# A change to a kernel

A Trainium2 kernel in Tile for eight cores. Each change is traced through the code before it is run; then its result is given, and at the end why.

## The inputs

From the reference program:

~~~python
kernel_name = 'mk_decoder_postln_d1_seqx_r4_db32fb'
~~~

The reference program's inputs, by name, type and shape, before any split over the cores:

~~~text
x: bfloat16 [8, 256, 256]
ctx_1024: bfloat16 [8, 120, 256]
L0_attn_Wq: bfloat16 [256, 1024]
L0_attn_Wk: bfloat16 [256, 1024]
L0_attn_Wv: bfloat16 [256, 1024]
L0_attn_Wo: bfloat16 [1024, 256]
L0_attn_bo: bfloat16 [256]
L0_xattn_Wq: bfloat16 [256, 256]
L0_xattn_Wk: bfloat16 [256, 256]
L0_xattn_Wv: bfloat16 [256, 256]
L0_xattn_gru_wih: bfloat16 [768, 256]
L0_xattn_gru_whh: bfloat16 [768, 256]
L0_xattn_gru_bih: bfloat16 [768]
L0_xattn_gru_bhh: bfloat16 [768]
L0_xattn_slot_norm_w: bfloat16 [256]
L0_xattn_input_norm_w: bfloat16 [256]
L0_ffn_gate_w: bfloat16 [256, 8]
L0_ffn_gate_b: bfloat16 [8]
L0_ffn_sh_w1: bfloat16 [256, 1024]
L0_ffn_sh_b1: bfloat16 [1024]
L0_ffn_sh_w2: bfloat16 [1024, 256]
L0_ffn_sh_b2: bfloat16 [256]
L0_ffn_ew1: bfloat16 [8, 256, 1024]
L0_ffn_eb1: bfloat16 [8, 1024]
L0_ffn_ew2: bfloat16 [8, 1024, 256]
L0_ffn_eb2: bfloat16 [8, 256]
~~~

## The kernel

This version passes the check below. Lines that stand in the diff are not repeated here, as marked.

~~~python
import numpy as np
import ml_dtypes
import concourse.bass as bass
import concourse.tile as tile
from concourse import mybir
BF = mybir.dt.bfloat16
F32 = mybir.dt.float32
ACT = mybir.ActivationFunctionType
ALU = mybir.AluOpType
AX = mybir.AxisListType
B8 = ("core_a", "core_b", "hbm")
# ... lines 12 to 35 stand in the diff
        tc.sbuf_pool(name="r", bufs=2) as rp,
        tc.psum_pool(name="ps", bufs=8) as pp,
# ... lines 38 to 100 stand in the diff
            b = wp.tile([128, 8, 256], BF, name=f"w2_{e}")
            sa = ins["L0_ffn_sh_w1"][:, :] if e == 0 else ins["L0_ffn_ew1"][e - 1]
            sb = ins["L0_ffn_sh_w2"][:, :] if e == 0 else ins["L0_ffn_ew2"][e - 1]
            SY.dma_start(out=a[:], in_=sa.rearrange("(c p) n -> p c n", p=128))
# ... lines 105 to 271 stand in the diff
            pst = bank()
            for c in range(2):
                V.tensor_copy(yb[:, c, :], y[:, c, :])
                S.activation(sq[:, c, :], y[:, c, :], ACT.Square)
            for k, src in enumerate((yb, sq)):
                for c in range(2):
                    T.matmul(pst[:, k * 256:(k + 1) * 256], mean1, src[:, c, :], start=(c == 0), stop=(c == 1))
            mu2 = tp.tile([128, 256], F32, name="mu2")
            S.activation(mu2[:], pst[:, 0:256], ACT.Square)
            rstd = tp.tile([128, 256], F32, name="rstd")
            V.tensor_tensor(rstd[:], pst[:, 256:512], mu2[:], ALU.subtract)
            rsqrt(rstd[:], rstd[:], epsL)
            xo = wp.tile([128, 2, 256], F32, name=name)
            xb = wp.tile([128, 2, 256], BF, name=name + "b")
# ... lines 286 to 379 stand in the diff
        pl = bank()
# ... lines 381 to 387 stand in the diff
        lg = tp.tile([128, 2, 8], F32, name="lg")
        V.tensor_copy(lg[:].rearrange("p t e -> p (t e)"), pl[:, 0:16])
        top = tp.tile([128, 2, 8], F32, name="top")
        hm = tp.tile([128, 2], F32, name="hm")
        th = tp.tile([128, 2, 8], F32, name="th")
        den = tp.tile([128, 2, 8], F32, name="den")
        zt = tp.tile([128, 2], F32, name="zt")
        s12 = tp.tile([128, 2], F32, name="s12")
        wgt = wp.tile([128, 2, 8], F32, name="wgt")
        for t in range(2):
            V.max(top[:, t, :], lg[:, t, :])
            V.tensor_scalar(hm[:, t:t + 1], top[:, t, 0:1], -0.5, None, ALU.mult)
            S.activation(th[:, t, :], lg[:, t, :], ACT.Tanh, bias=hm[:, t:t + 1], scale=0.5)
        V.tensor_scalar(den[:], th[:], -1.0, 1.0, ALU.mult, ALU.add)
        V.reciprocal(den[:], den[:])
        V.scalar_tensor_tensor(th[:], th[:], 1.0, den[:], ALU.add, ALU.mult)
        V.tensor_reduce(zt[:], th[:], AX.X, ALU.add)
        for t in range(2):
            V.scalar_tensor_tensor(den[:, t, :], lg[:, t, :], top[:, t, 1:2], th[:, t, :], ALU.is_ge, ALU.mult)
        V.tensor_reduce(s12[:], den[:], AX.X, ALU.add)
        V.scalar_tensor_tensor(s12[:], zt[:], 1e-9, s12[:], ALU.mult, ALU.add)
# ... lines 409 to 419 stand in the diff
            be = 64 if e == 0 else 8 * (e - 1)
            for i2 in range(4):
                ps = bank()
                for u in range(2):
                    ic = 2 * i2 + u
                    for c in range(2):
                        T.matmul(ps[:, u * 256:(u + 1) * 256], w1s[e][:, c, ic * 128:(ic + 1) * 128], x2b[:, c, :], start=(c == 0), stop=(c == 1))
                for u in range(2):
                    ic = 2 * i2 + u
                    S.activation(hT[:, ic, :], ps[:, u * 256:(u + 1) * 256], ACT.Gelu_apprx_tanh, bias=b1[:, be + ic:be + ic + 1])
            py = bank()
            for t in range(2):
                o = py[:, t * 256:(t + 1) * 256]
                ts_ = slice(t * 128, (t + 1) * 128)
                if e == 0:
                    for c in range(2):
# ... lines 436 to 442 stand in the diff
                o = py[:, t * 256:(t + 1) * 256]
                if e == 0:
                    V.tensor_copy(acc[:, t, :], o)
                else:
                    V.scalar_tensor_tensor(acc[:, t, :], o, wgt[:, t, e - 1:e], acc[:, t, :], ALU.mult, ALU.add)
        mine = wp.tile([128, 2, 256], BF, name="mine")
        for t in range(2):
            st6 = rp.tile([128, 6], F32, name="st6")
            mv = rp.tile([128, 2], F32, name="mv")
            V.bn_stats(st6[:], acc[:, t, :])
            V.bn_aggr(mv[:], st6[:])
            rsqrt(mv[:, 1:2], mv[:, 1:2], epsL)
            V.tensor_scalar(mine[:, t, :], acc[:, t, :], mv[:, 0:1], mv[:, 1:2], ALU.subtract, ALU.mult)
        every = wp.tile([128, 8, 2, 256], BF, name="every")
        with tc.collective(replica_groups=[list(range(8))], shared_outs=[every[:]], sems=1) as cc:
            (recv,) = cc.sems
            cc.remote_dma_broadcast_einops(every[:].rearrange("p r c d -> p r (c d)"), mine[:].rearrange("p c d -> p (c d)"), remote_sem=recv, repeat="R p f -> S p R f")
            cc.wait_inc(recv, 16, acquire=[every[:]])
        for t in range(2):
            eng = (SY, S)[t]
            eng.dma_start(out=out[:, t * 128:(t + 1) * 128, :].rearrange("r p d -> p r d"), in_=every[:, :, t, :])
~~~

## The check

Each version is built for the chip and then run in the instruction-level simulator with its race detector on. The run must end, and the outputs must be finite and agree with the reference within bounds. A version can fail by a data race, a semaphore race, a deadlock, NaN or inf, wrong values, a read of memory that it has not written, or a refusal by the build. The simulator fills memory that was never written with NaN and refuses most reads of bytes that still belong to an earlier tile. Tile gives a tile its slot at its first write; tiles of one tag take their slots in the order in which the code first writes them, while other ready work may be reordered; a deadlock over slots is found when the kernel is built.

## Change 1, to the kernel above

~~~diff
--- before.py
+++ after.py
@@ -12,24 +12,26 @@
 def input_shard_spec():
     return {"x": (B8, None, None), "ctx_1024": (B8, None, None)}
 def _consts():
-    c = np.zeros((128, 1152), np.float32)
+    c = np.zeros((128, 641), np.float32)
     c[:, 0:128] = np.eye(128)
     i = np.arange(128)
     c[:, 128:256] = np.where(i[None, :] > i[:, None], -1e9, 0.0)
     c[:, 256:264] = -1.0 * ((i[:, None] % 64) == np.arange(8)[None, :])
     c[:, 384:512] = 1.0 / 256
-    c[:, 512:640] = 1.0
     hi = np.float32(ml_dtypes.bfloat16(1e-6))
     lo = np.float32(ml_dtypes.bfloat16(np.float32(1e-6) - hi))
-    c[120, 640:768] = hi
-    c[121, 640:768] = lo
-    c[120:122, 768:1024] = 1.0
-    c[:, 1024:1152] = 2.0 * np.eye(128)
+    c[120, 640] = hi
+    c[121, 640] = lo
+    c[:, 512:640] = 2.0 * np.eye(128)
     return c.astype(ml_dtypes.bfloat16)
 def kernel(tc, ins, outs):
     nc = tc.nc
     out = outs[0]
     V, S, T, G, SY = nc.vector, nc.scalar, nc.tensor, nc.gpsimd, nc.sync
+    PE, EACT, EDVE, EPOOL = mybir.EngineType.PE, mybir.EngineType.Activation, mybir.EngineType.DVE, mybir.EngineType.Pool
+    LNEXP = "natural_log_exp_and_others"
+    EXPT = "exp_and_others"
+    GELU = "gelu_apprx_tanh_and_others"
     with (
         tc.sbuf_pool(name="w", bufs=1) as wp,
         tc.sbuf_pool(name="t", bufs=1) as tp,
@@ -38,63 +40,84 @@
     ):
         def bank(dt=F32):
             return pp.tile([128, 512] if dt == F32 else [128, 1024], dt, tag="bank", name="bank")
+        x_tok = wp.tile([128, 2, 256], BF, name="x_tok")
+        SY.dma_start(out=x_tok[:], in_=ins["x"][0].rearrange("(c p) d -> p c d", p=128))
+        ctab = nc.inline_tensor(_consts(), name="ctab")
+        cst = wp.tile([128, 640], BF, name="cst")
+        SY.dma_start(out=cst[:, 0:384], in_=ctab[:, 0:384])
+        ident = cst[:, 0:128]
+        maskS = cst[:, 128:256]
+        sel8 = cst[:, 256:264]
+        mean1 = cst[:, 384:512]
+        ident2 = cst[:, 512:640]
+        S.preload_act_table_set(LNEXP)
         eps = wp.tile([128, 2], F32, name="eps")
         V.memset(eps[:, 0:1], 1e-5)
         V.memset(eps[:, 1:2], 1e-6)
         epsL, epsR = eps[:, 0:1], eps[:, 1:2]
-        LNEXP = "natural_log_exp_and_others"
-        S.preload_act_table_set(LNEXP)
         def rsqrt(o, i, e, scale=1.0):
             S.activation(o, i, ACT.Ln, bias=e, scale=scale)
             S.activation(o, o, ACT.Exp, scale=-0.5)
-        x_tok = wp.tile([128, 2, 256], BF, name="x_tok")
-        SY.dma_start(out=x_tok[:], in_=ins["x"][0].rearrange("(c p) d -> p c d", p=128))
-        ctab = nc.inline_tensor(_consts(), name="ctab")
-        cst = wp.tile([128, 1152], BF, name="cst")
-        S.dma_start(out=cst[:], in_=ctab[:, :])
-        ident = cst[:, 0:128]
-        ident2 = cst[:, 1024:1152]
-        maskS = cst[:, 128:256]
-        sel8 = cst[:, 256:264]
-        mean1 = cst[:, 384:512]
-        ones128 = cst[:, 512:640]
-        def load_kxn(name, rows, cols, eng):
-            t = wp.tile([128, rows // 128, cols], BF, name=name.replace("L0_", ""))
-            eng.dma_start(out=t[:], in_=ins[name][:, :].rearrange("(c p) n -> p c n", p=128))
+        def wtile(name, rows, cols):
+            return wp.tile([128, rows // 128, cols], BF, name=name.replace("L0_", ""))
+        def kxn(name):
+            return ins[name][:, :].rearrange("(c p) n -> p c n", p=128)
+        wq = wtile("L0_attn_Wq", 256, 1024)
+        wk = wtile("L0_attn_Wk", 256, 1024)
+        wv = wtile("L0_attn_Wv", 256, 1024)
+        for g in range(4):
+            cs = slice(g * 256, (g + 1) * 256)
+            SY.dma_start(out=wq[:, :, cs], in_=kxn("L0_attn_Wq")[:, :, cs])
+            SY.dma_start(out=wk[:, :, cs], in_=kxn("L0_attn_Wk")[:, :, cs])
+            if g == 1:
+                SY.dma_start(out=cst[:, 384:640], in_=ctab[:, 384:640])
+            if g % 2 == 1:
+                cs = slice((g // 2) * 512, (g // 2 + 1) * 512)
+                SY.dma_start(out=wv[:, :, cs], in_=kxn("L0_attn_Wv")[:, :, cs])
+        ctx = wp.tile([128, 256], BF, name="ctx")
+        SY.dma_start(out=ctx[0:120, :], in_=ins["ctx_1024"][0])
+        def load(name, rows, cols):
+            t = wtile(name, rows, cols)
+            SY.dma_start(out=t[:], in_=kxn(name))
             return t
-        wq = load_kxn("L0_attn_Wq", 256, 1024, SY)
-        wk = load_kxn("L0_attn_Wk", 256, 1024, S)
-        wv = load_kxn("L0_attn_Wv", 256, 1024, SY)
-        ctx = wp.tile([128, 256], BF, name="ctx")
-        S.dma_start(out=ctx[0:120, :], in_=ins["ctx_1024"][0])
-        wih = load_kxn("L0_xattn_gru_wih", 768, 256, S)
-        whh = load_kxn("L0_xattn_gru_whh", 768, 256, SY)
-        xwq = load_kxn("L0_xattn_Wq", 256, 256, S)
-        xwk = load_kxn("L0_xattn_Wk", 256, 256, SY)
-        xwv = load_kxn("L0_xattn_Wv", 256, 256, S)
-        wo = load_kxn("L0_attn_Wo", 1024, 256, SY)
-        bo = wp.tile([1, 256], BF, name="bo")
-        SY.dma_start(out=bo[:], in_=ins["L0_attn_bo"][None, :])
+        xwq = load("L0_xattn_Wq", 256, 256)
+        xwk = load("L0_xattn_Wk", 256, 256)
+        xwv = load("L0_xattn_Wv", 256, 256)
+        wih = load("L0_xattn_gru_wih", 768, 256)
+        whh = load("L0_xattn_gru_whh", 768, 256)
+        wo = load("L0_attn_Wo", 1024, 256)
+        ones_f = wp.tile([128, 256], BF, name="ones_f")
+        V.memset(ones_f[:], 1.0)
+        pads = wp.tile([128, 1032], BF, name="pads")
+        V.memset(pads[:], 0.0)
+        bo_p, bhn_p, b2, gb_p = pads[:, 0:256], pads[:, 256:512], pads[:, 512:768], pads[:, 1024:1032]
+        mts = []
+        for g in range(4):
+            m = wp.tile([128, 2, 128], BF, name=f"m{g}")
+            G.memset(m[:], 0.0)
+            mts.append(m)
+        v_sb = wp.tile([128, 2, 16, 65], BF, name="v_sb")
+        G.memset(v_sb[:, :, :, 64:65], 1.0)
         norms = wp.tile([128, 2, 2], BF, name="norms")
-        with nc.allow_non_contiguous_dma(reason="small per-partition vectors"):
-            G.dma_start(out=norms[:, 0, :], in_=ins["L0_xattn_slot_norm_w"][:].rearrange("(c p) -> p c", p=128))
-            G.dma_start(out=norms[:, 1, :], in_=ins["L0_xattn_input_norm_w"][:].rearrange("(c p) -> p c", p=128))
+        rz_b = wp.tile([128, 1], BF, name="rz_b")
         VW = wp.tile([128, 768], BF, name="VW")
         G.memset(VW[96:128, :], 0.0)
-        G.dma_start(out=VW[120:121, :], in_=ins["L0_xattn_gru_bih"][None, :])
-        G.dma_start(out=VW[121:122, 0:512], in_=ins["L0_xattn_gru_bhh"][None, 0:512])
-        bhn = wp.tile([1, 256], BF, name="bhn")
-        SY.dma_start(out=bhn[:], in_=ins["L0_xattn_gru_bhh"][None, 512:768])
+        with nc.allow_non_contiguous_dma(reason="small per-partition vectors"):
+            SY.dma_start(out=norms[:, 0, :], in_=ins["L0_xattn_slot_norm_w"][:].rearrange("(c p) -> p c", p=128))
+            SY.dma_start(out=norms[:, 1, :], in_=ins["L0_xattn_input_norm_w"][:].rearrange("(c p) -> p c", p=128))
+            SY.dma_start(out=rz_b[:], in_=ctab[:, 640:641])
+        SY.dma_start(out=VW[120:121, :], in_=ins["L0_xattn_gru_bih"][None, :])
+        SY.dma_start(out=VW[121:122, 0:512], in_=ins["L0_xattn_gru_bhh"][None, 0:512])
+        SY.dma_start(out=bo_p[0:1, :], in_=ins["L0_attn_bo"][None, :])
+        SY.dma_start(out=bhn_p[0:1, :], in_=ins["L0_xattn_gru_bhh"][None, 512:768])
         b1raw = wp.tile([128, 128], BF, name="b1raw")
         SY.dma_start(out=b1raw[0:64, :], in_=ins["L0_ffn_eb1"][:, :].rearrange("e (c p) -> (e c) p", p=128))
         SY.dma_start(out=b1raw[64:72, :], in_=ins["L0_ffn_sh_b1"][:].rearrange("(c p) -> c p", p=128))
-        b2 = wp.tile([16, 256], BF, name="b2")
         SY.dma_start(out=b2[0:8, :], in_=ins["L0_ffn_eb2"][:, :])
         SY.dma_start(out=b2[8:9, :], in_=ins["L0_ffn_sh_b2"][None, :])
         gw = wp.tile([128, 2, 8], BF, name="gw")
         SY.dma_start(out=gw[:], in_=ins["L0_ffn_gate_w"][:, :].rearrange("(c p) e -> p c e", p=128))
-        gb = wp.tile([1, 8], BF, name="gb")
-        SY.dma_start(out=gb[:], in_=ins["L0_ffn_gate_b"][None, :])
+        SY.dma_start(out=gb_p[0:1, :], in_=ins["L0_ffn_gate_b"][None, :])
         w1s, w2s = [], []
         for e in range(9):
             a = wp.tile([128, 2, 1024], BF, name=f"w1_{e}")
@@ -105,167 +128,191 @@
             SY.dma_start(out=b[:], in_=sb.rearrange("(c p) n -> p c n", p=128))
             w1s.append(a)
             w2s.append(b)
-        ones_row = wp.tile([1, 256], BF, name="ones_row")
-        V.memset(ones_row[:], 1.0)
-        mts = []
-        for g in range(4):
-            m = wp.tile([128, 2, 128], BF, name=f"m{g}")
-            G.memset(m[:], 0.0)
-            mts.append(m)
-        v_sb = wp.tile([128, 2, 16, 65], BF, name="v_sb")
-        G.memset(v_sb[:, :, :, 64:65], 1.0)
         attn_t = wp.tile([128, 256], BF, name="attn_t")
         G.memset(attn_t[96:128, :], 1.0)
         e_t = wp.tile([128, 256], BF, name="e_t")
         G.memset(e_t[96:128, :], 1.0)
-        zl = wp.tile([128, 128], BF, name="zl")
-        G.dma_start(out=zl[:], in_=ctab[:, 640:768])
-        w9 = wp.tile([128, 2, 16], BF, name="w9")
+        w9 = wp.tile([128, 2, 128], BF, name="w9")
         G.memset(w9[:], 0.0)
         G.memset(w9[:, :, 8:9], 1.0)
         xT = wp.tile([128, 2, 256], BF, name="xT")
-        pt = bank(BF)
-        for c in range(2):
-            for t in range(2):
-                T.transpose(pt[:, c * 256 + t * 128:c * 256 + t * 128 + 128], x_tok[:, t, c * 128:(c + 1) * 128], ident)
-        V.tensor_copy(xT[:].rearrange("p c t -> p (c t)"), pt[:, 0:512])
         qT = wp.tile([128, 8, 256], BF, name="qT")
         kT = wp.tile([128, 8, 256], BF, name="kT")
-        for hq in range(4):
-            for w, dst, eng in ((wq, qT, 0), (wk, kT, 1)):
+        attnT = wp.tile([128, 8, 256], BF, name="attnT")
+        EO = (slice(0, 64), slice(64, 128))
+        st = [dict() for _ in range(4)]
+        def xpose():
+            pt = bank(BF)
+            for c in range(2):
+                for t in range(2):
+                    T.transpose(pt[:, c * 256 + t * 128:c * 256 + t * 128 + 128], x_tok[:, t, c * 128:(c + 1) * 128], ident)
+            V.tensor_copy(xT[:].rearrange("p c t -> p (c t)"), pt[:, 0:512])
+        def QK(g):
+            for w, dst, cp in ((wq, qT, S.copy), (wk, kT, S.copy if g % 2 else V.tensor_copy)):
                 ps = bank()
                 for u in range(2):
-                    hp = 2 * hq + u
+                    hp = 2 * g + u
                     for c in range(2):
                         T.matmul(ps[:, u * 256:(u + 1) * 256], w[:, c, hp * 128:(hp + 1) * 128], xT[:, c, :], start=(c == 0), stop=(c == 1))
-                d = dst[:, 2 * hq:2 * hq + 2, :].rearrange("p c t -> p (c t)")
-                if eng == 0:
-                    S.copy(d, ps[:])
-                else:
-                    V.tensor_copy(d, ps[:])
-        for t in range(2):
-            for hf in range(2):
-                ps = bank()
-                for c in range(2):
-                    T.matmul(ps[:], xT[:, c, t * 128:(t + 1) * 128], wv[:, c, hf * 512:(hf + 1) * 512], start=(c == 0), stop=(c == 1))
-                S.copy(v_sb[:, t, hf * 8:(hf + 1) * 8, 0:64], ps[:].rearrange("p (h d) -> p h d", h=8))
-        attnT = wp.tile([128, 8, 256], BF, name="attnT")
-        for g in range(4):
-            hps = (2 * g, 2 * g + 1)
-            m = mts[g]
+                cp(dst[:, 2 * g:2 * g + 2, :].rearrange("p c t -> p (c t)"), ps[:])
+        def Vp(i):
+            hf, t = divmod(i, 2)
+            ps = bank()
+            for c in range(2):
+                T.matmul(ps[:], xT[:, c, t * 128:(t + 1) * 128], wv[:, c, hf * 512:(hf + 1) * 512], start=(c == 0), stop=(c == 1))
+            V.tensor_copy(v_sb[:, t, hf * 8:(hf + 1) * 8, 0:64], ps[:].rearrange("p (h d) -> p h d", h=8))
+        def mask(g):
+            st[g]["S"] = [(bank(), bank()) for _ in range(2)]
             for ic in range(2):
                 n = 128 * (ic + 1)
-                bks = (bank(), bank())
                 for eo in range(2):
-                    o3 = bks[eo][:, 0:2 * n].rearrange("p (h j) -> p h j", h=2)
+                    o3 = st[g]["S"][ic][eo][:, 0:2 * n].rearrange("p (h j) -> p h j", h=2)
                     T.matmul(o3[:, :, n - 128:n], ident, maskS.unsqueeze(1).to_broadcast([128, 2, 128]), start=True, stop=False, skip_group_check=True)
+        def scores(g):
+            for ic in range(2):
+                n = 128 * (ic + 1)
+                bks = st[g]["S"][ic]
                 for u in range(2):
                     for eo in range(2):
-                        r = slice(eo * 64, eo * 64 + 64)
-                        T.matmul(bks[eo][:, u * n:(u + 1) * n], qT[r, hps[u], ic * 128:(ic + 1) * 128], kT[r, hps[u], 0:n], start=False, stop=True, skip_group_check=True)
+                        T.matmul(bks[eo][:, u * n:(u + 1) * n], qT[EO[eo], 2 * g + u, ic * 128:(ic + 1) * 128], kT[EO[eo], 2 * g + u, 0:n], start=False, stop=True, skip_group_check=True)
                 for eo in range(2):
-                    V.tensor_reduce(m[:, ic, eo * 64 + 2 * g:eo * 64 + 2 * g + 2], bks[eo][:, 0:2 * n].rearrange("p (h j) -> p h j", h=2), AX.X, ALU.max)
+                    V.tensor_reduce(mts[g][:, ic, eo * 64 + 2 * g:eo * 64 + 2 * g + 2], bks[eo][:, 0:2 * n].rearrange("p (h j) -> p h j", h=2), AX.X, ALU.max)
+        def mtr(g):
             pm = bank(BF)
             for ic in range(2):
-                T.transpose(pm[:, ic * 128:(ic + 1) * 128], m[:, ic, :], ident)
-            mT = rp.tile([128, 256], BF, name="mT")
+                T.transpose(pm[:, ic * 128:(ic + 1) * 128], mts[g][:, ic, :], ident)
+            st[g]["mT"] = mT = rp.tile([128, 256], BF, name="mT")
             V.tensor_copy(mT[:], pm[:, 0:256])
-            PT = []
+        def exps(g):
+            mT = st[g]["mT"]
+            st[g]["PT"] = []
             for jc in range(2):
                 n = 256 - 128 * jc
                 bks = (bank(), bank())
                 for u in range(2):
                     for eo in range(2):
-                        r = slice(eo * 64, eo * 64 + 64)
-                        T.matmul(bks[eo][:, u * n:(u + 1) * n], kT[r, hps[u], jc * 128:(jc + 1) * 128], qT[r, hps[u], 256 - n:256], start=True, stop=False)
-                        T.matmul(bks[eo][:, u * n:(u + 1) * n], sel8[r, hps[u]:hps[u] + 1].to_broadcast([64, 128]), mT[r, 256 - n:256], start=False, stop=True)
+                        T.matmul(bks[eo][:, u * n:(u + 1) * n], kT[EO[eo], 2 * g + u, jc * 128:(jc + 1) * 128], qT[EO[eo], 2 * g + u, 256 - n:256], start=True, stop=False)
+                    for eo in range(2):
+                        T.matmul(bks[eo][:, u * n:(u + 1) * n], sel8[EO[eo], 2 * g + u:2 * g + u + 1].to_broadcast([64, 128]), mT[EO[eo], 256 - n:256], start=False, stop=True)
                 row = []
                 for eo in range(2):
                     p = rp.tile([128, 2, n], BF, name=f"PT{jc}{eo}")
                     S.activation(p[:].rearrange("p h i -> p (h i)"), bks[eo][:, 0:2 * n], ACT.Exp, scale=0.125)
                     G.affine_select(p[:, :, 0:128], p[:, :, 0:128], pattern=[[0, 2], [1, 128]], compare_op=ALU.is_ge, fill=0.0, base=0, channel_multiplier=-1)
                     row.append(p)
-                PT.append(row)
-            an = rp.tile([128, 2, 256], BF, name="an")
+                st[g]["PT"].append(row)
+        def av(g):
+            PT = st[g]["PT"]
+            st[g]["an"] = an = rp.tile([128, 2, 256], BF, name="an")
             for ic in range(2):
                 po = bank()
                 for u in range(2):
                     for eo in range(2):
                         hh = 2 * u + eo
-                        h = 4 * g + hh
                         o = po[:, hh * 65:(hh + 1) * 65]
-                        T.matmul(o, PT[0][eo][:, u, ic * 128:(ic + 1) * 128], v_sb[:, 0, h, :], start=True, stop=(ic == 0))
+                        T.matmul(o, PT[0][eo][:, u, ic * 128:(ic + 1) * 128], v_sb[:, 0, 4 * g + hh, :], start=True, stop=(ic == 0))
                         if ic == 1:
-                            T.matmul(o, PT[1][eo][:, u, :], v_sb[:, 1, h, :], start=False, stop=True)
+                            T.matmul(o, PT[1][eo][:, u, :], v_sb[:, 1, 4 * g + hh, :], start=False, stop=True)
                 p3 = po[:, 0:260].rearrange("p (h d) -> p h d", h=4)
                 rs = rp.tile([128, 4, 1], F32, name="rs")
                 V.reciprocal(rs[:], p3[:, :, 64:65])
                 V.tensor_tensor(an[:, ic, :].rearrange("p (h d) -> p h d", h=4), p3[:, :, 0:64], rs[:].to_broadcast([128, 4, 64]), ALU.mult)
+        def atr(g):
+            an = st[g]["an"]
             pa = bank(BF)
             for u in range(2):
                 for ic in range(2):
                     T.transpose(pa[:, u * 256 + ic * 128:u * 256 + (ic + 1) * 128], an[:, ic, u * 128:(u + 1) * 128], ident)
             S.copy(attnT[:, 2 * g:2 * g + 2, :].rearrange("p c t -> p (c t)"), pa[:, 0:512])
-        csq = tp.tile([128, 256], F32, name="csq")
-        cms = tp.tile([128, 1], F32, name="cms")
-        S.activation(csq[0:120, :], ctx[0:120, :], ACT.Square, accum_out=cms[0:120, :])
-        rsqrt(cms[0:120, :], cms[0:120, :], epsR[0:120, :], 1.0 / 256)
-        pn = tp.tile([128, 256], BF, name="pn")
-        V.tensor_scalar(pn[0:120, :], ctx[0:120, :], cms[0:120, :], None, ALU.mult)
         pnT = tp.tile([128, 2, 120], BF, name="pnT")
-        pb = bank(BF)
-        for c in range(2):
-            T.transpose(pb[:, c * 128:c * 128 + 120], pn[0:120, c * 128:(c + 1) * 128], ident[0:120, 0:120])
-        for c in range(2):
-            V.tensor_scalar(pnT[:, c, :], pb[:, c * 128:c * 128 + 120], norms[:, 1, c:c + 1], None, ALU.mult)
         g_sb = tp.tile([128, 2, 256], BF, name="g_sb")
-        pg = bank()
-        for jc in range(2):
+        A = wp.tile([128, 2, 128], BF, name="A")
+        wvT = tp.tile([128, 2, 256], BF, name="wvT")
+        vpT = tp.tile([128, 2, 120], BF, name="vpT")
+        wihT = tp.tile([128, 2, 768], BF, name="wihT")
+        whhTs = [wp.tile([128, 2, 768], BF, name=f"whhT{i}") for i in range(3)]
+        b1 = wp.tile([128, 72], F32, name="b1")
+        def pre_ctx():
+            csq = tp.tile([128, 256], F32, name="csq")
+            cms = tp.tile([128, 1], F32, name="cms")
+            S.activation(csq[0:120, :], ctx[0:120, :], ACT.Square, accum_out=cms[0:120, :])
+            rsqrt(cms[0:120, :], cms[0:120, :], epsR[0:120, :], 1.0 / 256)
+            pn = tp.tile([128, 256], BF, name="pn")
+            V.tensor_scalar(pn[0:120, :], ctx[0:120, :], cms[0:120, :], None, ALU.mult)
+            pb = bank(BF)
+            for c in range(2):
+                T.transpose(pb[:, c * 128:c * 128 + 120], pn[0:120, c * 128:(c + 1) * 128], ident[0:120, 0:120])
+            for c in range(2):
+                V.tensor_scalar(pnT[:, c, :], pb[:, c * 128:c * 128 + 120], norms[:, 1, c:c + 1], None, ALU.mult)
+        def pre_G():
+            pg = bank()
+            for jc in range(2):
+                for oc in range(2):
+                    T.matmul(pg[:, jc * 256:(jc + 1) * 256], xwk[:, oc, jc * 128:(jc + 1) * 128], xwq[:, oc, :], start=(oc == 0), stop=(oc == 1))
+            S.copy(g_sb[:].rearrange("p c t -> p (c t)"), pg[:])
+            pw = bank(BF)
+            for jc in range(2):
+                for oc in range(2):
+                    T.transpose(pw[:, jc * 256 + oc * 128:jc * 256 + (oc + 1) * 128], xwv[:, oc, jc * 128:(jc + 1) * 128], ident)
+            V.tensor_copy(wvT[:].rearrange("p c t -> p (c t)"), pw[:, 0:512])
+        def pre_A():
+            pA = bank()
+            for c in range(2):
+                for jc in range(2):
+                    T.matmul(pA[:, c * 128:c * 128 + 120], g_sb[:, jc, c * 128:(c + 1) * 128], pnT[:, jc, :], start=(jc == 0), stop=(jc == 1))
+            for c in range(2):
+                V.tensor_scalar(A[:, c, 0:120], pA[:, c * 128:c * 128 + 120], norms[:, 0, c:c + 1], None, ALU.mult)
+            pv = bank()
             for oc in range(2):
-                T.matmul(pg[:, jc * 256:(jc + 1) * 256], xwk[:, oc, jc * 128:(jc + 1) * 128], xwq[:, oc, :], start=(oc == 0), stop=(oc == 1))
-        V.tensor_copy(g_sb[:].rearrange("p c t -> p (c t)"), pg[:])
-        A = wp.tile([128, 2, 128], BF, name="A")
-        pA = bank()
-        for c in range(2):
-            for jc in range(2):
-                T.matmul(pA[:, c * 128:c * 128 + 120], g_sb[:, jc, c * 128:(c + 1) * 128], pnT[:, jc, :], start=(jc == 0), stop=(jc == 1))
-        for c in range(2):
-            V.tensor_scalar(A[:, c, 0:120], pA[:, c * 128:c * 128 + 120], norms[:, 0, c:c + 1], None, ALU.mult)
-        wvT = tp.tile([128, 2, 256], BF, name="wvT")
-        pw = bank(BF)
-        for jc in range(2):
-            for oc in range(2):
-                T.transpose(pw[:, jc * 256 + oc * 128:jc * 256 + (oc + 1) * 128], xwv[:, oc, jc * 128:(jc + 1) * 128], ident)
-        V.tensor_copy(wvT[:].rearrange("p c t -> p (c t)"), pw[:, 0:512])
-        vpT = tp.tile([128, 2, 120], BF, name="vpT")
-        pv = bank()
-        for oc in range(2):
-            for jc in range(2):
-                T.matmul(pv[:, oc * 128:oc * 128 + 120], wvT[:, jc, oc * 128:(oc + 1) * 128], pnT[:, jc, :], start=(jc == 0), stop=(jc == 1))
-        for oc in range(2):
-            V.tensor_copy(vpT[:, oc, :], pv[:, oc * 128:oc * 128 + 120])
-        wihT = tp.tile([128, 2, 768], BF, name="wihT")
-        whhT = wp.tile([128, 2, 768], BF, name="whhT")
-        for src, dst in ((wih, wihT), (whh, whhT)):
-            for c in range(2):
-                px = bank(BF)
-                for gc in range(6):
-                    T.transpose(px[:, gc * 128:(gc + 1) * 128], src[:, gc, c * 128:(c + 1) * 128], ident)
-                if src is wih:
-                    V.tensor_copy(dst[:, c, :], px[:, 0:768])
-                else:
-                    V.tensor_copy(dst[:, c, 0:512], px[:, 0:512])
-                    V.tensor_scalar(dst[:, c, 512:768], px[:, 512:768], 0.5, None, ALU.mult)
-        V.tensor_scalar(bhn[:], bhn[:], 0.5, None, ALU.mult)
-        for (lo, hi) in ((0, 512), (512, 768)):
-            px = bank()
-            for oc in range(2):
-                T.matmul(px[0:120, 0:hi - lo], vpT[:, oc, :], wihT[:, oc, lo:hi], start=(oc == 0), stop=(oc == 1))
-            S.copy(VW[0:120, lo:hi], px[0:120, 0:hi - lo])
-        b1 = wp.tile([128, 72], F32, name="b1")
-        px = bank(BF)
-        T.transpose(px[:, 0:72], b1raw[0:72, :], ident[0:72, 0:72])
-        V.tensor_copy(b1[:], px[:, 0:72])
+                for jc in range(2):
+                    T.matmul(pv[:, oc * 128:oc * 128 + 120], wvT[:, jc, oc * 128:(oc + 1) * 128], pnT[:, jc, :], start=(jc == 0), stop=(jc == 1))
+            S.copy(vpT[:], pv[:, 0:256].rearrange("p (c m) -> p c m", c=2)[:, :, 0:120])
+        def pre_wih(c):
+            px = bank(BF)
+            for gc in range(6):
+                T.transpose(px[:, gc * 128:(gc + 1) * 128], wih[:, gc, c * 128:(c + 1) * 128], ident)
+            S.copy(wihT[:, c, :], px[:, 0:768])
+        def pre_whh(c):
+            px = bank(BF)
+            for gc in range(6):
+                T.transpose(px[:, gc * 128:(gc + 1) * 128], whh[:, gc, c * 128:(c + 1) * 128], ident)
+            V.tensor_copy(whhTs[0][:, c, 0:512], px[:, 0:512])
+            V.tensor_scalar(whhTs[0][:, c, 512:768], px[:, 512:768], 0.5, None, ALU.mult)
+            for i in (1, 2):
+                G.tensor_scalar(whhTs[i][:, c, :], whhTs[0][:, c, :], 0.5 ** i, 0.0, ALU.mult, ALU.add)
+        def pre_VW():
+            for (lo, hi) in ((0, 512), (512, 768)):
+                px = bank()
+                for oc in range(2):
+                    T.matmul(px[0:120, 0:hi - lo], vpT[:, oc, :], wihT[:, oc, lo:hi], start=(oc == 0), stop=(oc == 1))
+                S.copy(VW[0:120, lo:hi], px[0:120, 0:hi - lo])
+            V.tensor_scalar(bhn_p[0:1, :], bhn_p[0:1, :], 0.5, None, ALU.mult)
+        def pre_b1():
+            px = bank(BF)
+            T.transpose(px[:, 0:72], b1raw[0:72, :], ident[0:72, 0:72])
+            V.tensor_copy(b1[:], px[:, 0:72])
+        fill = {3: [pre_ctx, pre_G], 4: [pre_A, lambda: pre_wih(0), lambda: pre_wih(1)], 5: [lambda: pre_whh(0), pre_VW, lambda: pre_whh(1)], 6: [pre_b1]}
+        with tc.manual_schedule(engines={PE}):
+            xpose()
+            for s in range(7):
+                if s < 4:
+                    QK(s)
+                    Vp(s)
+                    mask(s)
+                for f in fill.get(s, [])[:1]:
+                    f()
+                if 0 <= s - 3 < 4:
+                    atr(s - 3)
+                if 0 <= s - 2 < 4:
+                    av(s - 2)
+                if 0 <= s - 1 < 4:
+                    mtr(s - 1)
+                if s < 4:
+                    scores(s)
+                for f in fill.get(s, [])[1:]:
+                    f()
+                if 0 <= s - 1 < 4:
+                    exps(s - 1)
         def ln_T(y, name):
             yb = tp.tile([128, 2, 256], BF, name="yb")
             sq = tp.tile([128, 2, 256], BF, name="sq")
@@ -286,94 +333,103 @@
             for c in range(2):
                 V.tensor_tensor(xo[:, c, :], y[:, c, :], pst[:, 0:256], ALU.subtract)
             for c in range(2):
-                V.tensor_tensor(xo[:, c, :], xo[:, c, :], rstd[:], ALU.mult)
-                V.tensor_copy(xb[:, c, :], xo[:, c, :])
+                V.tensor_tensor(xb[:, c, :], xo[:, c, :], rstd[:], ALU.mult)
+            for c in range(2):
+                G.tensor_tensor(xo[:, c, :], xo[:, c, :], rstd[:], ALU.mult)
             return xo, xb
-        py = bank()
-        for c in range(2):
-            o = py[:, c * 256:(c + 1) * 256]
-            cs = slice(c * 128, (c + 1) * 128)
-            T.matmul(o, ident, xT[:, c, :], start=True, stop=False)
-            T.matmul(o, bo[0:1, cs], ones_row[0:1, :], start=False, stop=False)
-            for hp in range(8):
-                T.matmul(o, wo[:, hp, cs], attnT[:, hp, :], start=False, stop=(hp == 7))
-        y1 = tp.tile([128, 2, 256], F32, name="y1")
-        for c in range(2):
-            S.copy(y1[:, c, :], py[:, c * 256:(c + 1) * 256])
-        x1, x1b = ln_T(y1, "x1")
-        st, sb = x1, x1b
-        for it in range(3):
-            sq = tp.tile([128, 2, 256], BF, name="ssq")
-            for c in range(2):
-                V.tensor_tensor(sq[:, c, :], sb[:, c, :], sb[:, c, :], ALU.mult)
-            pr = bank()
-            for c in range(2):
-                T.matmul(pr[0:120, 0:256], A[:, c, 0:120], sb[:, c, :], start=(c == 0), stop=(c == 1))
-            pss = bank()
-            for c in range(2):
-                T.matmul(pss[:, 0:256], mean1, sq[:, c, :], start=(c == 0), stop=(c == 1))
-            rr = tp.tile([128, 256], F32, name="rr")
-            rsqrt(rr[0:120, :], pss[0:120, 0:256], epsR[0:120, :])
-            sc = tp.tile([128, 256], F32, name="sc")
-            mx = tp.tile([128, 1], F32, name="mx")
-            V.tensor_tensor_reduce(sc[0:120, :], pr[0:120, 0:256], rr[0:120, :], 1.0 / 16, -3.0e38, ALU.mult, ALU.max, mx[0:120, :])
-            nmx = tp.tile([128, 1], F32, name="nmx")
-            V.tensor_scalar(nmx[0:120, :], mx[0:120, :], -1.0, None, ALU.mult)
-            zs = tp.tile([128, 1], F32, name="zs")
-            S.activation(e_t[0:120, :], sc[0:120, :], ACT.Exp, bias=nmx[0:120, :], accum_out=zs[0:120, :])
-            rz = tp.tile([128, 1], F32, name="rz")
-            V.reciprocal(rz[0:120, :], zs[0:120, :])
-            V.tensor_scalar(zl[0:120, :], ones128[0:120, :], rz[0:120, :], None, ALU.mult)
-            psn = bank()
-            T.matmul(psn[:, 0:256], zl[0:122, :], e_t[0:122, :], start=True, stop=True)
-            rsn = tp.tile([128, 256], F32, name="rsn")
-            V.reciprocal(rsn[0:120, :], psn[0:120, 0:256])
-            V.scalar_tensor_tensor(attn_t[0:120, :], e_t[0:120, :], rz[0:120, :], rsn[0:120, :], ALU.mult, ALU.mult)
-            pR = bank()
-            pZ = bank()
-            pX = bank()
-            pH = bank()
-            for ps, base in ((pR, 0), (pZ, 256)):
-                for u in range(2):
-                    o = ps[:, u * 256:(u + 1) * 256]
-                    cs = slice(base + u * 128, base + (u + 1) * 128)
+        with tc.manual_schedule(engines={PE, EACT, EDVE, EPOOL}):
+            py = bank()
+            y1 = tp.tile([128, 2, 256], F32, name="y1")
+            for c in range(2):
+                o = py[:, c * 256:(c + 1) * 256]
+                cs = slice(c * 128, (c + 1) * 128)
+                T.matmul(o, ident, xT[:, c, :], start=True, stop=False)
+                T.matmul(o, bo_p[:, cs], ones_f[:], start=False, stop=False)
+                for hp in range(8):
+                    T.matmul(o, wo[:, hp, cs], attnT[:, hp, :], start=False, stop=(hp == 7))
+                S.copy(y1[:, c, :], py[:, c * 256:(c + 1) * 256])
+            x1, x1b = ln_T(y1, "x1")
+            h, hb = x1, x1b
+            for it in range(3):
+                k = 0.5 ** it
+                sq = tp.tile([128, 2, 256], BF, name="ssq")
+                pr, pss = bank(), bank()
+                for c in range(2):
+                    V.tensor_tensor(sq[:, c, :], hb[:, c, :], hb[:, c, :], ALU.mult)
+                for c in range(2):
+                    T.matmul(pr[0:120, 0:256], A[:, c, 0:120], hb[:, c, :], start=(c == 0), stop=(c == 1))
+                for c in range(2):
+                    T.matmul(pss[:, 0:256], mean1, sq[:, c, :], start=(c == 0), stop=(c == 1))
+                pR, pZ, pX, pH = bank(), bank(), bank(), bank()
+                for u in range(2):
+                    o = pH[:, u * 256:(u + 1) * 256]
+                    cs = slice(512 + u * 128, 512 + (u + 1) * 128)
+                    T.matmul(o, bhn_p[:, u * 128:(u + 1) * 128], ones_f[:], start=True, stop=False)
                     for c in range(2):
-                        T.matmul(o, whhT[:, c, cs], sb[:, c, :], start=(u == 0 and c == 0), stop=False, skip_group_check=True)
-            for u in range(2):
-                o = pH[:, u * 256:(u + 1) * 256]
-                cs = slice(512 + u * 128, 512 + (u + 1) * 128)
-                T.matmul(o, bhn[0:1, u * 128:(u + 1) * 128], ones_row[0:1, :], start=True, stop=False)
-                for c in range(2):
-                    T.matmul(o, whhT[:, c, cs], sb[:, c, :], start=False, stop=(c == 1))
-            for ps, base, st0 in ((pR, 0, False), (pX, 512, True), (pZ, 256, False)):
-                for u in range(2):
-                    T.matmul(ps[:, u * 256:(u + 1) * 256], VW[0:122, base + u * 128:base + (u + 1) * 128], attn_t[0:122, :], start=st0, stop=True, skip_group_check=not st0)
-            tr = tp.tile([128, 2, 256], F32, name="tr")
-            tz = tp.tile([128, 2, 256], F32, name="tz")
-            nn = tp.tile([128, 2, 256], F32, name="nn")
-            omz = tp.tile([128, 2, 256], F32, name="omz")
-            zh = tp.tile([128, 2, 256], F32, name="zh")
-            st2 = wp.tile([128, 2, 256], F32, name=f"st{it}")
-            sb2 = wp.tile([128, 2, 256], BF, name=f"sb{it}")
-            for u in range(2):
-                S.activation(tr[:, u, :], pR[:, u * 256:(u + 1) * 256], ACT.Tanh, scale=0.5)
-                V.scalar_tensor_tensor(tr[:, u, :], tr[:, u, :], 1.0, pH[:, u * 256:(u + 1) * 256], ALU.add, ALU.mult)
-                V.tensor_tensor(tr[:, u, :], tr[:, u, :], pX[:, u * 256:(u + 1) * 256], ALU.add)
-                S.activation(nn[:, u, :], tr[:, u, :], ACT.Tanh)
-            for u in range(2):
-                S.activation(tz[:, u, :], pZ[:, u * 256:(u + 1) * 256], ACT.Tanh, scale=0.5)
-                V.tensor_scalar(omz[:, u, :], tz[:, u, :], -0.5, 0.5, ALU.mult, ALU.add)
-                V.tensor_scalar(tz[:, u, :], tz[:, u, :], 0.5, 0.5, ALU.mult, ALU.add)
-                G.tensor_tensor(zh[:, u, :], tz[:, u, :], st[:, u, :], ALU.mult)
-            for u in range(2):
-                V.tensor_tensor(nn[:, u, :], nn[:, u, :], omz[:, u, :], ALU.mult)
-                V.tensor_tensor(sb2[:, u, :], nn[:, u, :], zh[:, u, :], ALU.add)
-                G.tensor_tensor(st2[:, u, :], nn[:, u, :], zh[:, u, :], ALU.add)
-            st, sb = st2, sb2
-        y2 = tp.tile([128, 2, 256], F32, name="y2")
-        for c in range(2):
-            V.tensor_tensor(y2[:, c, :], st[:, c, :], x1[:, c, :], ALU.add)
-        x2, x2b = ln_T(y2, "x2")
+                        T.matmul(o, whhTs[it][:, c, cs], hb[:, c, :], start=False, stop=(c == 1))
+                for ps, base in ((pR, 0), (pZ, 256)):
+                    for u in range(2):
+                        o = ps[:, u * 256:(u + 1) * 256]
+                        cs = slice(base + u * 128, base + (u + 1) * 128)
+                        for c in range(2):
+                            T.matmul(o, whhTs[it][:, c, cs], hb[:, c, :], start=(u == 0 and c == 0), stop=False, skip_group_check=True)
+                rr = tp.tile([128, 256], F32, name="rr")
+                rsqrt(rr[0:120, :], pss[0:120, 0:256], epsR[0:120, :], k * k)
+                sc = tp.tile([128, 256], F32, name="sc")
+                mx = tp.tile([128, 1], F32, name="mx")
+                V.tensor_tensor_reduce(sc[0:120, :], pr[0:120, 0:256], rr[0:120, :], k / 16, -3.0e38, ALU.mult, ALU.max, mx[0:120, :])
+                nmx = tp.tile([128, 1], F32, name="nmx")
+                V.tensor_scalar(nmx[0:120, :], mx[0:120, :], -1.0, None, ALU.mult)
+                zs = tp.tile([128, 1], F32, name="zs")
+                S.activation(e_t[0:120, :], sc[0:120, :], ACT.Exp, bias=nmx[0:120, :], accum_out=zs[0:120, :])
+                rz = tp.tile([128, 1], F32, name="rz")
+                with nc.allow_low_precision(reason="bf16 matmul weights"):
+                    V.reciprocal(rz_b[0:120, :], zs[0:120, :])
+                V.reciprocal(rz[0:120, :], zs[0:120, :])
+                psn = bank()
+                T.matmul(psn[:, 0:256], rz_b[0:122, 0:1].to_broadcast([122, 128]), e_t[0:122, :], start=True, stop=True)
+                e2 = tp.tile([128, 256], BF, name="e2")
+                V.tensor_scalar(e2[0:120, :], e_t[0:120, :], rz[0:120, :], None, ALU.mult)
+                rsn = tp.tile([128, 256], F32, name="rsn")
+                S.activation(rsn[0:120, :], psn[0:120, 0:256], ACT.Ln)
+                S.activation(rsn[0:120, :], rsn[0:120, :], ACT.Exp, scale=-1.0)
+                S.preload_act_table_set(EXPT)
+                V.tensor_tensor(attn_t[0:120, :], e2[0:120, :], rsn[0:120, :], ALU.mult)
+                for ps, base, st0 in ((pR, 0, False), (pX, 512, True), (pZ, 256, False)):
+                    for u in range(2):
+                        T.matmul(ps[:, u * 256:(u + 1) * 256], VW[0:122, base + u * 128:base + (u + 1) * 128], attn_t[0:122, :], start=st0, stop=True, skip_group_check=not st0)
+                tr = tp.tile([128, 2, 256], F32, name="tr")
+                tz = tp.tile([128, 2, 256], F32, name="tz")
+                nn = tp.tile([128, 2, 256], F32, name="nn")
+                omz = tp.tile([128, 2, 256], F32, name="omz")
+                zh = tp.tile([128, 2, 256], F32, name="zh")
+                h2 = wp.tile([128, 2, 256], F32, name=f"h{it}")
+                hb2 = wp.tile([128, 2, 256], BF, name=f"hb{it}")
+                S.activation(tr[:, 0, :], pR[:, 0:256], ACT.Tanh, scale=0.5)
+                S.activation(tr[:, 1, :], pR[:, 256:512], ACT.Tanh, scale=0.5)
+                S.activation(tz[:, 0, :], pZ[:, 0:256], ACT.Tanh, scale=0.5)
+                S.activation(tz[:, 1, :], pZ[:, 256:512], ACT.Tanh, scale=0.5)
+                for u in range(2):
+                    V.scalar_tensor_tensor(tr[:, u, :], tr[:, u, :], 1.0, pH[:, u * 256:(u + 1) * 256], ALU.add, ALU.mult)
+                    V.tensor_tensor(tr[:, u, :], tr[:, u, :], pX[:, u * 256:(u + 1) * 256], ALU.add)
+                    S.activation(nn[:, u, :], tr[:, u, :], ACT.Tanh)
+                S.preload_act_table_set(LNEXP)
+                for u in range(2):
+                    G.tensor_scalar(omz[:, u, :], tz[:, u, :], -1.0 / k, 1.0 / k, ALU.mult, ALU.add)
+                V.scalar_tensor_tensor(zh[:, 0, :], tz[:, 0, :], 1.0, h[:, 0, :], ALU.add, ALU.mult)
+                V.tensor_tensor(nn[:, 0, :], nn[:, 0, :], omz[:, 0, :], ALU.mult)
+                V.tensor_tensor(hb2[:, 0, :], nn[:, 0, :], zh[:, 0, :], ALU.add)
+                V.scalar_tensor_tensor(zh[:, 1, :], tz[:, 1, :], 1.0, h[:, 1, :], ALU.add, ALU.mult)
+                V.tensor_tensor(nn[:, 1, :], nn[:, 1, :], omz[:, 1, :], ALU.mult)
+                V.tensor_tensor(hb2[:, 1, :], nn[:, 1, :], zh[:, 1, :], ALU.add)
+                for u in range(2):
+                    G.tensor_tensor(h2[:, u, :], nn[:, u, :], zh[:, u, :], ALU.add)
+                h, hb = h2, hb2
+            y2 = tp.tile([128, 2, 256], F32, name="y2")
+            for c in range(2):
+                V.scalar_tensor_tensor(y2[:, c, :], h[:, c, :], 0.125, x1[:, c, :], ALU.mult, ALU.add)
+            x2, x2b = ln_T(y2, "x2")
+            S.preload_act_table_set(GELU)
         x2l = wp.tile([128, 2, 256], BF, name="x2l")
         for c in range(2):
             V.tensor_tensor(x2l[:, c, :], x2[:, c, :], x2b[:, c, :], ALU.subtract)
@@ -381,7 +437,7 @@
         for t in range(2):
             o = pl[:, t * 8:(t + 1) * 8]
             ts_ = slice(t * 128, (t + 1) * 128)
-            T.matmul(o, ones_row[0:1, 0:128], gb[0:1, :], start=True, stop=False)
+            T.matmul(o, ones_f[:, 0:128], gb_p, start=True, stop=False)
             for c in range(2):
                 T.matmul(o, x2b[:, c, ts_], gw[:, c, :], start=False, stop=False)
                 T.matmul(o, x2l[:, c, ts_], gw[:, c, :], start=False, stop=(c == 1))
@@ -409,11 +465,11 @@
         V.reciprocal(s12[:], s12[:])
         V.tensor_tensor(wgt[:], den[:], s12[:].unsqueeze(2).to_broadcast([128, 2, 8]), ALU.mult)
         V.tensor_copy(w9[:, :, 0:8], wgt[:])
-        w9T = tp.tile([16, 256], BF, name="w9T")
+        w9T = tp.tile([128, 256], BF, name="w9T")
         px = bank(BF)
         for t in range(2):
-            T.transpose(px[0:16, t * 128:(t + 1) * 128], w9[:, t, :], ident)
-        V.tensor_copy(w9T[:], px[0:16, 0:256])
+            T.transpose(px[:, t * 128:(t + 1) * 128], w9[:, t, :], ident)
+        V.tensor_copy(w9T[:], px[:, 0:256])
         acc = wp.tile([128, 2, 256], F32, name="acc")
         for e in range(9):
             hT = rp.tile([128, 8, 256], BF, name="hT")
@@ -436,7 +492,7 @@
                         cs = slice(t * 256 + c * 128, t * 256 + (c + 1) * 128)
                         T.matmul(py[:, cs], x2b[:, c, ts_], ident2, start=(c == 0), stop=False, skip_group_check=True)
                         T.matmul(py[:, cs], x2l[:, c, ts_], ident2, start=False, stop=False, skip_group_check=True)
-                    T.matmul(o, w9T[0:9, ts_], b2[0:9, :], start=False, stop=False, skip_group_check=True)
+                    T.matmul(o, w9T[:, ts_], b2, start=False, stop=False, skip_group_check=True)
                 for ic in range(8):
                     T.matmul(o, hT[:, ic, ts_], w2s[e][:, ic, :], start=(e > 0 and ic == 0), stop=(ic == 7), skip_group_check=(e == 0))
             for t in range(2):
~~~

### Trace

1. Hunks in order.
- Consts shrink from 1152 to 641 columns: ident2 moves to 512:640, and the 1e-6 hi/lo pair to column 640, rows 120 and 121.
- Loads move to the SY queue and are split. Padded tiles `pads` and `ones_f` replace one-row tiles; `rz_b` replaces `zl`; `w9` grows to 128 columns.
- Attention becomes a seven-step pipeline under `manual_schedule(engines={PE})`, with side work in `fill`. It uses tag `bank` (8 slots) and pool `rp` (2 slots).
- `whhTs` becomes three scaled copies, made on Pool.
- `ln_T` writes `xb` on VectorE and `xo` in place on Pool.
- The GRU loop runs in a manual order of four engines, with a state scaled by 2 per trip, and table preloads are added.
- Gate bias, `w9T` and `b2` go to 128 partitions.

2. Constants. `cst` is 640 wide; DMAs write 0:384 and 384:640, so every read slice (ident, maskS, sel8, mean1, ident2) has a writer. `ctab[:, 640:641]` goes to `rz_b` inside the non-contiguous block, and column 640 is the last of 641. Closed.

3. Padded rows: is any contracted row unwritten? `V.memset(pads[:], 0.0)` covers all 1032 columns. DMAs then put bo, bhn and gb in row 0 and b2 in rows 0 to 8. With `ones_f` all 1.0, a 128-row contraction adds row 0 once. `w9` is zero but for column 8 (1.0) and columns 0:8 (wgt), so the transpose gives 128 written rows, with rows 9 to 127 zero. `V.tensor_copy(w9T[:], px[:, 0:256])` copies all of them. `b2` rows 9 and up are zero and finite. Closed.

4. `VW`. Rows 96:128 are zeroed; row 120 gets bih, row 121 gets bhh 0:512, and `S.copy(VW[0:120, lo:hi], ...)` fills the rest. Row 121 at 512:768 stays 0, as the n gate needs with bhn apart. The memset comes first in code and overlaps the others, so Tile orders them.

5. Load slices. QK(g) reads columns 256g to 256g+255 of wq and wk, which is the DMA slice for g. Vp(i) uses `divmod(i, 2)`: i=0,1 give half 0 for t=0,1; i=2,3 give half 1. av(0) at s=2 reads heads 0–3, made at s=0,1; av(1) at s=3 reads heads 4–7 of the same half; av(2) at s=4 reads half 1, made at s=2,3. Column 64 comes from the memset. Closed.

6. Bank slots: can the manual PE order starve? At s=0 there are xpose 1, QK 2, Vp 1, mask 4: eight first writes, none blocked for good. mask(s) holds four banks until scores(s). At s=3 PE needs, in between, pre_ctx 1, atr(0) 1, av(1) 2, mtr(2) 1: five tiles over the four other banks. Strict rotation would ask mtr(2) for the first mask bank, whose release needs the later scores(3).

7. Does allocation rotate strictly? Tile takes slots from a free pool once their accessors finish. pre_ctx's bank is freed by VectorE reads of `pb`, atr's by an `S.copy`, av's by the reciprocal and multiply. None of these waits on scores(3), so a fifth tile finds a free bank. At s=4 to 6 no mask bank is held; after `scores` at s≤3, exps takes four banks with nothing held beyond VectorE's max. The code supports no cycle, though this rests on the free pool.

8. rp slots. PT(g) is written at s=g+1 and last read by av(g) at s=g+2, before exps(g+1). an(g) is written at s=g+2 and read by atr(g) at s=g+3, before av(g+1). mT(g) lives within one step. Two slots suffice.

9. PSUM accumulation in mask and scores. The mask matmul has start=True and covers columns n-128:n of both heads. For ic=1, columns 0:128 of each head have clear bits, so the score matmul with start=False overwrites there and adds elsewhere. The Trainium skill's PSUM page gives exactly this rule for bits over a bank. Other tiles between them use other banks. In exps, eo 0 and 1 have separate banks, and u=0 of a bank ends before u=1 starts, so row tiles 0–63 and 64–127 never share a bank. Closed.

10. py with `S.copy(y1[:, c, :], ...)` inside the c loop: ScalarE reads the bank that PE writes next. Tile serializes a same-bank pair on two engines, and c=1's start clears bits only, after the c=0 data is complete. Closed.

11. GRU banks. First writes run pr, pss, pH, pR, pZ, psn, pX: seven of eight. All readers of the previous trip stand earlier in the code, so a sequential order satisfies every wait. pR starts only at u=0,c=0; u=1 overwrites on clear bits; VW adds afterwards. pX starts per u with one matmul each.

12. Scaling. Let the true state be k·h. For k=1: zh=(tz+1)h=2z·h, omz=1−tz=2(1−z), so the new h is twice the true one. For k=0.5: omz=2(1−tz)=4(1−z) and zh=2z·h=4z·true, so the sum is 4 times. For k=0.25 it is 8 times, and y2 uses 0.125. `whhTs[it]` carries 0.5^it; Ln takes k² on mean(hb²); the logits take k/16. The n slice and bhn each hold 0.5 once, matching (tanh+1)·pH. Closed.

13. Slot sum. psn contracts 122 rows: rz_b rows 0–119 hold 1/zs, rows 120–121 the hi/lo pair, and e_t rows 120–121 stay 1.0 from `G.memset(e_t[96:128, :], 1.0)`. So psn is the sum plus 1e-6, positive, and Ln then Exp at −1 gives the reciprocal. Does rz_b survive trips? VectorE rewrites rows 0:120 only. The bf16 output stands under `allow_low_precision`. attn_t rows 120–121 also stay 1.0.

14. Engine legality. Pool touches only SBUF, among others whhTs, xo, omz, h2. VectorE instructions take one PSUM tensor each. In `ln_T`, Pool overwrites xo after VectorE read it; that is a tracked write-after-read. x2l reads x2 after Pool's write.

15. Tables. LNEXP covers Ln and Exp, EXPT covers Tanh, and LNEXP returns before the next rsqrt. GELU precedes the router's Tanh; the skill says loads are placed where a function's set is missing, so a wrong set costs time only.

16. Weighing. No unwritten read, shape fault or scaling error was found. The riskiest new access is mtr(2)'s bank at s=3 with four mask banks held; it closes by the VectorE reads that free `pb` and the free-pool allocation. Rounding grows only by the bf16 `e2`. The forecast is a pass, with a slot deadlock as the leading alternative.

Verdict before the run: it passes the check (chance of passing: 82 in 100).

### Result

The version was refused by the build.

~~~text
ValueError: Not enough space for pool "r" with 17.1875 kb per partition, max_allocated=0 in MemoryType.SB. There was 15.34375 kb per partition left
Pool allocated at kernel.py:48
~~~

## Trying a fix

The message refuses SBUF pool "r": it needs 17.1875 kb per partition, 15.34375 is left, so 1888 bytes are missing. Its tags hold 8800 bytes after padding, mostly `hT` (4096) and the `PT` tiles, times `bufs=2`: 17600 bytes. The change left "r" as it was; pools "w" and "t" grew before it. The largest addition is the line `whhTs = [...]`, three 3072-byte tiles in place of one; `pads`, `w9` and `e2` add more than the smaller `cst` returns. No step counted SBUF. A repair must free at least 1888 bytes and keep the scaled copies. `y1` and `y2` are separate 2048-byte tags in "t" with disjoint lives: `ln_T(y1, "x1")` reads `y1` last, long before `y2` is written. One shared tag suffices.

~~~diff
--- before.py
+++ after.py
@@ -340,5 +340,5 @@
         with tc.manual_schedule(engines={PE, EACT, EDVE, EPOOL}):
             py = bank()
-            y1 = tp.tile([128, 2, 256], F32, name="y1")
+            y1 = tp.tile([128, 2, 256], F32, tag="y", name="y1")
             for c in range(2):
                 o = py[:, c * 256:(c + 1) * 256]
@@ -426,5 +426,5 @@
                     G.tensor_tensor(h2[:, u, :], nn[:, u, :], zh[:, u, :], ALU.add)
                 h, hb = h2, hb2
-            y2 = tp.tile([128, 2, 256], F32, name="y2")
+            y2 = tp.tile([128, 2, 256], F32, tag="y", name="y2")
             for c in range(2):
                 V.scalar_tensor_tensor(y2[:, c, :], h[:, c, :], 0.125, x1[:, c, :], ALU.mult, ALU.add)
~~~

Sharing frees 2048 bytes, so 17.34375 kb stands against 17.1875, with 160 bytes spare. The write of `y2` now waits for the readers of `y1`; all stand earlier in the same manual block, as with `yb` and `rstd` on their second use, so no cycle arises. The risk is a fault that the refusal hid: a bank deadlock, a race, or values out of bounds in the scaled state. The trace's checks of these make a pass likelier than not. Chance of passing: 82 in 100.

The patched version passed the check.

The run confirms that one shared tag for `y1` and `y2` frees enough SBUF, and it shows none of the feared later faults in the simulator; the patched version was not run on a chip. The patch cures the fault. It gives up no overlap, since `y2` depends on every reader of `y1` through `x1`, but leaves little space. Letting the `h{it}` tiles alternate over two slots would be another place.

## Why change 1 failed

The deciding rule comes from the message: all pools open together must fit in one partition. The Trainium skill's SBUF page puts the usable space at about 208 KiB. Before the change these lines were protected by slack. Pools `w` and `t` grow by 6368 bytes net, so the passing kernel left 22080 bytes for the same `r`, a slack of 4480.

On a chip. The build refuses this version, so no program exists and nothing reaches a chip.

The trace in hindsight. No step added up SBUF. Step 1 noted "`whhTs` becomes three scaled copies, made on Pool" and step 12 checked their scale only; their 6144 extra bytes per partition were assumed to fit. Step 16's "No unwritten read, shape fault or scaling error was found" leaves space out of its list.

Every tile's shape stands in the kernel or the diff. With padding, 165440 for `w`, 31680 for `t` and 17600 for `r` make 214720, above about 208 KiB (about 212,800) by about 1,900, so the failure could be forecast. Even the growth alone, 6.2 KiB per partition beside eighteen resident expert weight tiles of 4096 bytes each, called for the sum.

Step 1 is also wrong on the engine: VectorE writes `whhTs[0]`, and only copies 1 and 2 are made on Pool. Step 7's "with nothing held beyond VectorE's max" leaves out pre_G's two banks at s=3, taken between scores(3) and exps(2); `S.copy` and `V.tensor_copy` free them, so its conclusion stands. Step 16's "Rounding grows only by the bf16 `e2`" leaves out that Ln and Exp now stand in for VectorE's reciprocal of `psn`. None of these caused the refusal.

The patched version keeps the bank order, the scaling and the padded rows of steps 2 to 15 and passed, which supports them in the simulator; step 7's free-pool argument is borne out by its build, where a deadlock over slots would be found. Step 16's rank of slot deadlock as leading alternative was misplaced.

To carry over. When a change adds, multiplies or widens SBUF tiles, above all in a kernel that keeps all its weights in SBUF, sum every open SBUF pool per partition, with `bufs` and with small-partition tiles at full row size, against about 208 KiB before studying schedules.
